# A change to a kernel

A Trainium2 kernel in raw Bass. Each change is traced through the code before it is run; then its result is given, and at the end why.

## The inputs

From the reference program:

~~~python
kernel_name = 'mk_seq_postln_d1_jaxref_r4_32d902'
_drawn_inputs = setup_inputs
def setup_inputs(seed: int=0):
    np.random.seed(seed)
    _w = jnp.asarray
    def _L0_attn_setup():
        import jax, jax.numpy as jnp
        import numpy as np
        B, N, D_IN, D_OUT, HEADS = (4, 1024, 256, 256, 16)
        D_HEAD = D_OUT // HEADS
        key = jax.random.key(seed)
        ks = jax.random.split(key, 5)
        x = jax.random.normal(ks[0], (B, N, D_IN), dtype=jnp.float32)
        s_in = 1.0 / np.sqrt(D_IN)
        s_out = 1.0 / np.sqrt(D_OUT)
        Wq = jax.random.normal(ks[1], (D_IN, D_OUT), dtype=jnp.float32) * s_in
        Wk = jax.random.normal(ks[2], (D_IN, D_OUT), dtype=jnp.float32) * s_in
        Wv = jax.random.normal(ks[3], (D_IN, D_OUT), dtype=jnp.float32) * s_in
        Wo = jax.random.normal(ks[4], (D_OUT, D_OUT), dtype=jnp.float32) * s_out
        bo = jnp.zeros((D_OUT,), dtype=jnp.float32)
        return {'x': x, 'Wq': Wq, 'Wk': Wk, 'Wv': Wv, 'Wo': Wo, 'bo': bo}
    _L0_attn_in = _L0_attn_setup()
    def _L0_ffn_setup():
        import jax, jax.numpy as jnp
        import numpy as np
        TOP_K = 2
        CAP_FACTOR = 1.25
        def _gelu(x):
            return 0.5 * x * (1.0 + jnp.tanh(jnp.sqrt(2.0 / jnp.pi) * (x + 0.044715 * x ** 3)))
        key = jax.random.key(seed)
        ks = jax.random.split(key, 6)
        B, S, D, F, E = (4, 512, 256, 1024, 8)
        return {'hidden_states': jax.random.normal(ks[0], (B, S, D), dtype=jnp.float32), 'wr': jax.random.normal(ks[1], (E, D), dtype=jnp.float32) * 0.02, 'w1': jax.random.normal(ks[2], (E, D, F), dtype=jnp.float32) * 0.02, 'b1': jnp.zeros((E, F), dtype=jnp.float32), 'w2': jax.random.normal(ks[3], (E, F, D), dtype=jnp.float32) * 0.02, 'b2': jnp.zeros((E, D), dtype=jnp.float32)}
    _L0_ffn_in = _L0_ffn_setup()
    _d = {'L0_attn_x': _L0_attn_in['x'], 'L0_attn_Wq': _L0_attn_in['Wq'], 'L0_attn_Wk': _L0_attn_in['Wk'], 'L0_attn_Wv': _L0_attn_in['Wv'], 'L0_attn_Wo': _L0_attn_in['Wo'], 'L0_attn_bo': _L0_attn_in['bo'], 'L0_ffn_wr': _L0_ffn_in['wr'], 'L0_ffn_w1': _L0_ffn_in['w1'], 'L0_ffn_b1': _L0_ffn_in['b1'], 'L0_ffn_w2': _L0_ffn_in['w2'], 'L0_ffn_b2': _L0_ffn_in['b2']}
    _x0 = _d['L0_attn_x']
    _d['L0_attn_x'] = jax.random.normal(jax.random.fold_in(jax.random.key(seed), 1), (16, 1024, 256), dtype=_x0.dtype)
    del _x0
    return _d
def setup_inputs(seed=0):
    import zlib
    import numpy as np
    out = dict(_drawn_inputs(seed))
    spreads = {'L0_attn_bo': (0.0, 0.1), 'L0_ffn_b1': (0.0, 0.306), 'L0_ffn_b2': (0.0, 0.1)}
    factors = {'L0_attn_Wq': 8.0, 'L0_attn_Wk': 8.0, 'L0_attn_Wv': 8.0, 'L0_attn_Wo': 8.0}
    for name, (base, spread) in spreads.items():
        noise = np.random.default_rng([zlib.crc32(name.encode()), seed]).standard_normal(out[name].shape)
        drawn = base * np.exp(spread * noise) if base else spread * noise
        out[name] = jnp.asarray(drawn.astype(out[name].dtype))
    for name, factor in factors.items():
        out[name] = (out[name] * factor).astype(out[name].dtype)
    return out
~~~

## The kernel

This version passes the check below. Parts that the changes do not touch are left out, as marked.

~~~python
import numpy as np
import concourse.bass as bass
from concourse import mybir
from contextlib import ExitStack
def build(nc, x, x_t, wq, wk, wv_t, wo, wo_t, bo, bo_t, wr_t, w1, b1_t, w2, b2, out):
    F = mybir.dt.float32
    R = mybir.dt.float32r
    I = mybir.dt.int32
    ALU = mybir.AluOpType
    ACT = mybir.ActivationFunctionType
    X = mybir.AxisListType.X
    NB, N, D = x.shape
    E, _, FF = w1.shape
    P = 128
    T = NB * N
    TILES = N // P
    PAIRS = TILES // 2
    DK = D // P
    FT = FF // P
    CAP = max(8, int(T * 2 // E * 1.25))
    SLOTS = E * CAP
    TCOLS = SLOTS // P
    BLK = 256
    UNITS = 4
    BT = BLK // P
    BLOCKS = CAP // BLK
    HEADS = 16
    CTX_SCALE = 1.0 / float(np.sqrt(D // HEADS)) / D
    EPS = 1e-5
    DROPPED = float(2 ** 23)
# ... lines 31 to 33 left out
    x1_dram = nc.dram_tensor("x1_rows", (T + BLK, D), F, kind="Internal").ap()
    EW = 4
    table_dram = nc.dram_tensor("slot_table", (SLOTS, EW), I, kind="Internal").ap()
# ... lines 37 to 39 left out
    table_rows = table_dram.rearrange("(p c) w -> p (c w)", p=P)
    outer = ExitStack()
    with outer:
        def sem(name):
            return outer.enter_context(nc.semaphore(name))
        def sems(name, n):
            return [sem(f"{name}{i}") for i in range(n)]
        apart = sem("apart")
        def wait_apart(eng, which, value):
            eng.wait_ge(which, value)
            eng.sem_inc(apart, 1)
        def keep(name, shape, dt=F):
            return outer.enter_context(nc.sbuf_tensor(name, shape, dt))
        ident = keep("ident", [P, P])
# ... lines 54 to 62 left out
        def load_expert(sp, e):
            sp.dma_start(w_raw[:, 0:W1].rearrange("p (k f) -> p k f", k=DK),
                         w1[e, :, :].rearrange("(k p) f -> p k f", p=P)).then_inc(w_loaded, 16)
            sp.dma_start(w_raw[:, W1:2 * W1].rearrange("p (k d) -> p k d", k=FT),
                         w2[e, :, :].rearrange("(k p) d -> p k d", p=P)).then_inc(w_loaded, 16)
        with ExitStack() as phase:
            def sb(name, shape, dt=F):
                return phase.enter_context(nc.sbuf_tensor(name, shape, dt))
            def ps(name, shape):
                return phase.enter_context(nc.psum_tensor(name, shape, F))
            DX = D + E
# ... lines 74 to 173 left out
            def batches(eng, body, peeled=1):
                for pair in range(peeled):
                    for u in range(2):
                        body(pair, u, pair == 0 and u == 0, False)
                with eng.Fori(peeled, NB // 2 - 1) as pair:
                    for u in range(2):
                        body(pair, u, False, False)
                for u in range(2):
                    body(NB // 2 - 1, u, False, u == 1)
            block_a = phase.enter_context(nc.Block())
            @block_a.sync
            def _(sp):
                def load_xt(b, k):
                    sp.dma_start(xt_raw[:, k * N:(k + 1) * N], xt_rows[b][:, k, :]).then_inc(xt_loaded, 16)
                def load_x(b, u, j):
                    two = slice(2 * j, 2 * j + 2)
                    sp.dma_start(x_raw[u][:, two, 0:D], x_rows[b].rearrange("p (t d) -> p t d", d=D)[:, two, :]).then_inc(x_loaded[u], 16)
                def column_chunks(w):
                    return w.rearrange("(k p) d -> p k d", p=P)
# ... lines 193 to 212 left out
                sp.wait_ge(pads_made, 2)
                sp.dma_start(table_rows, pad_entries[:, :, :].rearrange("p c w -> p (c w)")).then_inc(pads_stored, 16)
                for t in range(BT):
                    sp.dma_start(x1_dram[T + t * P:T + (t + 1) * P, :], zero_rows[:, :]).then_inc(pads_stored, 16)
                load_expert(sp, 0)
                sp.dma_start(b1_sb[:, :], b1_t).then_inc(bias_loaded, 16)
# ... lines 219 to 221 left out
                def rows_half(b, half):
                    return b.rearrange("p (t d) -> p t d", d=D)[:, half * TILES // 2:(half + 1) * TILES // 2, :]
                def store_alone(b, half):
                    sp.wait_ge(alone_done, 2 * b + half + 1)
                    sp.dma_start(rows_half(out_store[b], half), alone[:, half * TILES // 2:(half + 1) * TILES // 2, :]).then_inc(alone_stored, 16)
                def store_x1(b, u, half):
                    sp.wait_ge(x1_done, 2 * b + half + 1)
                    sp.dma_start(rows_half(x1_store[b], half), x1_sb[u][:, half * TILES // 2:(half + 1) * TILES // 2, 0:D]).then_inc(x1_stored[u], 16)
                def body(pair, u, x_left=True, xt_left=True, second=False):
                    b = pair * 2 + u
                    if x_left:
# ... lines 233 to 266 left out
            def _(pool):
                count = [0]
                def made(ins):
                    count[0] += 1
                    ins.then_inc(const_step, 1)
                    pool.wait_ge(const_step, count[0])
# ... lines 273 to 286 left out
                made(nc.gpsimd.tensor_copy(slot_next[:, :], slot_base[:, :]))
                made(nc.gpsimd.tensor_scalar(slot_end[:, :], slot_base[:, :], float(CAP), None, ALU.add))
                nc.gpsimd.memset(minus_half[:, :], -0.5).then_inc(consts_made, 1)
                nc.gpsimd.memset(zero_rows[:, :], 0.0).then_inc(pads_made, 1)
# ... lines 291 to 294 left out
                def norm_chain(b):
                    if not (isinstance(b, int) and b == 0):
                        pool.wait_ge(x1_done, 2 * b)
                    wait_apart(pool, mean_done, b + 1)
                    nc.gpsimd.tensor_scalar(rstd[:, :], mean_var[:, :, 1], EPS, None, ALU.add).then_inc(norm_step, 1)
                    pool.wait_ge(norm_step, 3 * b + 1)
                    nc.gpsimd.tensor_tensor(rstd[:, :], rstd[:, :], minus_half[:, :], ALU.pow).then_inc(norm_step, 1)
                    pool.wait_ge(norm_step, 3 * b + 2)
                    nc.gpsimd.tensor_tensor(nshift[:, :], mean_var[:, :, 0], rstd[:, :], ALU.mult).then_inc(norm_step, 1)
                    wait_apart(pool, norm_step, 3 * b + 3)
                    nc.gpsimd.tensor_scalar(nshift[:, :], nshift[:, :], -1.0, None, ALU.mult).then_inc(norm_ready, 1)
                def norm_again(b, u):
                    if not (isinstance(b, int) and b < 2):
                        pool.wait_ge(alone_done, 2 * b - 2)
                    nc.gpsimd.tensor_tensor(again[u][:, :], mean_var[:, :, 1], rstd[:, :], ALU.mult).then_inc(again_step, 1)
                    pool.wait_ge(again_step, 3 * b + 1)
                    nc.gpsimd.tensor_tensor(again[u][:, :], again[u][:, :], rstd[:, :], ALU.mult).then_inc(again_step, 1)
                    wait_apart(pool, again_step, 3 * b + 2)
                    nc.gpsimd.tensor_scalar(again[u][:, :], again[u][:, :], EPS, None, ALU.add).then_inc(again_step, 1)
                    pool.wait_ge(again_step, 3 * b + 3)
                    nc.gpsimd.tensor_tensor(again[u][:, :], again[u][:, :], minus_half[:, :], ALU.pow).then_inc(again_done, 1)
                def scatter(b, u):
                    wait_apart(pool, slots_ready, b + 1)
                    for t in range(TILES):
                        for c in range(2):
                            pool.indirect_dma_start(
                                out=table_dram, out_offset=bass.IndirectOffsetOnAxis(ap=where[u][:, c, t:t + 1], axis=0),
                                in_=entry[u][:, c, t, :], in_offset=None,
                                bounds_check=SLOTS - 1, oob_is_err=False).then_inc(entries_written[u], 16)
                pool.wait_ge(pads_stored, 16 * (1 + BT))
                def body(pair, u, first, last):
                    b = pair * 2 + u
                    if not first:
                        norm_chain(b - 1)
                        norm_again(b - 1, 1 - u)
                        scatter(b - 1, 1 - u)
                batches(pool, body, peeled=2)
                norm_chain(NB - 1)
                norm_again(NB - 1, 1)
                scatter(NB - 1, 1)
                for u in range(2):
                    pool.wait_ge(entries_written[u], 16 * 2 * TILES * (NB // 2))
            @block_a.scalar
            def _(act):
                def split_xt_hi(b, u, first=False):
                    act.wait_ge(xt_loaded, 32 * (b + 1))
                    if not first:
                        act.wait_ge(k_ready, PAIRS * (b - 1))
                    nc.scalar.activation(xt_hi[u], xt_raw[:, :], ACT.Copy).then_inc(xt_hi_done, 1)
                def k_softmax(b, u, o):
                    act.wait_ge(k_max_done, DK * b + o + 1)
                    nc.scalar.activation(k_exp[:, o, :], k_ps[:, :], ACT.Exp, bias=nk_max[:, u, o:o + 1],
                                         accum_out=zk[:, u, o:o + 1]).then_inc(k_exp_done, 1)
                def q_softmax(b, u, j, x_free=None):
                    act.wait_ge(q_max_done, PAIRS * b + j + 1)
                    for t in (2 * j, 2 * j + 1):
                        nc.scalar.activation(q_exp[u][:, t, :], q_ps[:, t % 2, 0:D], ACT.Exp,
                                             bias=nq_max[:, u, t:t + 1], accum_out=zq[:, u, t:t + 1]).then_inc(q_exp_done, 1)
                    if x_free is not None:
                        act.wait_ge(r_done, x_free)
                    nc.scalar.activation(x_raw[u][:, 2 * j:2 * j + 2, D:DX], q_ps[:, :, D:DX], ACT.Copy).then_inc(lx_done, 1)
                def normalize(b, u, half):
                    if half == 0:
                        act.wait_ge(norm_ready, b + 1)
                    for t in range(half * TILES // 2, (half + 1) * TILES // 2):
                        ins = nc.scalar.activation(x1_sb[u][:, t, 0:D], x1_sb[u][:, t, 0:D], ACT.Identity,
                                                   bias=nshift[:, t:t + 1], scale=rstd[:, t:t + 1])
                    ins.then_inc(x1_done, 1)
                def renormalize(b, u):
                    act.wait_ge(again_done, b + 1)
                    if not (isinstance(b, int) and b == 0):
                        act.wait_ge(alone_stored, 32 * b)
                    for half in range(2):
                        for t in range(half * TILES // 2, (half + 1) * TILES // 2):
                            ins = nc.scalar.activation(alone[:, t, :], x1_sb[u][:, t, 0:D], ACT.Copy, scale=again[u][:, t:t + 1])
                        ins.then_inc(alone_done, 1)
                def gate_exp(b):
                    act.wait_ge(gap_ready, b + 1)
                    nc.scalar.activation(gap_exp[:, :], gap[:, :], ACT.Exp).then_inc(gap_exp_done, 1)
# ... lines 374 to 380 left out
                def split_weights_hi(half):
                    if half == 0:
                        act.wait_ge(w_loaded, 32)
                        act.wait_ge(k_ready, PAIRS * NB)
                    nc.scalar.activation(w_hi[0][:, half * W1:(half + 1) * W1], w_raw[:, half * W1:(half + 1) * W1],
                                         ACT.Copy).then_inc(w_hi_done, 1)
                def body(pair, u, first, last):
                    b = pair * 2 + u
                    more = not last
                    split_next = not (isinstance(pair, int) and pair == NB // 2 - 1)
                    def kt_out(j):
                        act.wait_ge(kt_ready, PAIRS * b + j + 1)
                        if j >= 2:
                            act.wait_ge(kt_used, PAIRS * b + j - 1)
                        elif not first:
                            act.wait_ge(kt_used, PAIRS * b)
                        nc.scalar.activation(kt[:, j % 2, :], t_ps[:, j % 2, :], ACT.Copy).then_inc(kt_done, 1)
                    def qt(j):
                        act.wait_ge(qt_ready, PAIRS * b + j + 1)
                        if j >= 2:
                            act.wait_ge(o_ready, TILES * b + 2 * j - 2)
                        elif not first:
                            act.wait_ge(o_ready, TILES * b - 2 + 2 * j)
                        nc.scalar.activation(qt_hi[:, j % 2, :], t_ps[:, j % 2, :], ACT.Copy).then_inc(qt_hi_done, 1)
# ... lines 405 to 454 left out
            def _(dve):
                V = nc.vector
# ... lines 457 to 468 left out
                def split_xt_lo(b, u):
                    dve.wait_ge(xt_hi_done, b + 1)
                    V.tensor_tensor(xt_lo[u], xt_raw[:, :], xt_hi[u].bitcast(F), ALU.subtract).then_inc(xt_lo_done, 1)
# ... lines 472 to 478 left out
                def k_maximum(b, u, o):
                    dve.wait_ge(k_ready, PAIRS * b + 2 * o + 2)
                    V.reduce_max(nk_max[:, u, o:o + 1], k_ps[:, :], X, negate=True).then_inc(k_max_done, 1)
                def q_maximum(b, u, j):
                    dve.wait_ge(q_ready, PAIRS * b + j + 1)
                    V.reduce_max(nq_max[:, u, 2 * j:2 * j + 2], q_ps[:, :, 0:D], X, negate=True).then_inc(q_max_done, 1)
                for j in range(PAIRS):
                    if j == 1:
# ... lines 487 to 501 left out
                ROUTE_STEPS = 25
                def router(b, u, state):
                    logit = x1_sb[u][:, :, D:DX]
                    def step(ins):
                        ins.then_inc(route_step, 1)
                        state["k"] += 1
                        dve.wait_ge(route_step, ROUTE_STEPS * b + state["k"])
# ... lines 509 to 523 left out
                    def scale_gap():
                        dve.wait_ge(norm_ready, b + 1)
                        V.tensor_tensor(gap[:, :], gap[:, :], rstd[:, :], ALU.mult).then_inc(gap_ready, 1)
                    def ranked():
                        dve.wait_ge(rank_ready, b + 1)
                        step(V.tensor_tensor(slot[:, :, :], rank_ps, over_tiles(slot_next[:, :]), ALU.add))
                        V.tensor_tensor(slot_next[:, :], slot_next[:, :], total_ps, ALU.add)
                    def place():
                        step(V.tensor_tensor(late[:, :, :], slot[:, :, :], over_tiles(slot_end[:, :]), ALU.is_ge))
                        step(V.scalar_tensor_tensor(slot[:, :, :], late[:, :, :], DROPPED, slot[:, :, :], ALU.mult, ALU.add))
# ... lines 534 to 554 left out
                    def gates():
                        gate = entry[u][:, :, :, 2].bitcast(F)
                        dve.wait_ge(gap_exp_done, b + 1)
                        step(V.tensor_scalar(gate_sum[:, :], gap_exp[:, :], 1.0, None, ALU.add))
                        step(V.reciprocal(gate[:, 0, :], gate_sum[:, :]))
                        V.tensor_tensor(gate[:, 1, :], gap_exp[:, :], gate[:, 0, :], ALU.mult).then_inc(slots_ready, 1)
                        assert state["k"] == ROUTE_STEPS, state["k"]
                    return choose, scale_gap, ranked, place, address, gates
                def split_weights_lo(half):
                    part = slice(half * W1, (half + 1) * W1)
                    dve.wait_ge(w_hi_done, half + 1)
                    V.tensor_tensor(w_lo[0][:, part], w_raw[:, part], w_hi[0][:, part].bitcast(F), ALU.subtract).then_inc(w_split, 1)
                def statistics(b, u):
                    for t in range(TILES):
                        V.bn_stats(stats[:, t, :], x1_sb[u][:, t, 0:D]).then_inc(stats_done, 1)
                    if not (isinstance(b, int) and b == 0):
                        dve.wait_ge(again_done, b)
                    wait_apart(dve, stats_done, TILES * (b + 1))
                    for t in range(TILES):
                        ins = V.bn_aggr(mean_var[:, t, :], stats[:, t, :])
                    ins.then_inc(mean_done, 1)
                def body(pair, u, first, last):
                    b = pair * 2 + u
                    prev = pair if u == 1 else pair - 1
# ... lines 579 to 596 left out
                    dve.wait_ge(z_done, 3 * b + 2)
                    V.tensor_scalar(rzk[:, :], rzk[:, :], CTX_SCALE, None, ALU.mult).then_inc(z_done, 1)
                    if not first:
                        scale_gap()
# ... lines 601 to 620 left out
                    def qt(j):
                        dve.wait_ge(qt_hi_done, PAIRS * b + j + 1)
                        V.tensor_tensor(qt_lo[:, j % 2, :], t_ps[:, j % 2, :], qt_hi[:, j % 2, :].bitcast(F),
                                        ALU.subtract).then_inc(qt_lo_done, 1)
                    def residual(j):
                        if j == 0:
                            dve.wait_ge(lx_done, PAIRS * (b + 1))
                            if not (isinstance(pair, int) and pair == 0):
                                dve.wait_ge(x1_stored[u], 32 * pair)
                                dve.wait_ge(alone_done, 2 * b - 2)
                        for t in (2 * j, 2 * j + 1):
                            dve.wait_ge(o_ready, TILES * b + t + 1)
                            V.scalar_tensor_tensor(x1_sb[u][:, t, :], y_at[t % 2], rzq[:, t:t + 1], x_raw[u][:, t, :],
                                                   ALU.mult, ALU.add).then_inc(r_done, 1)
# ... lines 635 to 663 left out
                def plan_next(ins):
                    nonlocal steps
                    ins.then_inc(plan_step, 1)
                    steps += 1
                    dve.wait_ge(plan_step, steps)
# ... lines 669 to 680 left out
            def _(pe):
                def product(dst, a, b, start, stop):
                    nc.tensor.matmul(dst, a[0], b[0], start=start, stop=False)
                    nc.tensor.matmul(dst, a[0], b[1], start=False, stop=False)
                    return nc.tensor.matmul(dst, a[1], b[0], start=False, stop=stop)
# ... lines 686 to 690 left out
                def k_logits(b, u, j, start_of_all=False):
                    o, h = j // 2, j % 2
                    if h == 0 and not (start_of_all and o == 0):
                        pe.wait_ge(k_exp_done, DK * b + o)
                    for i in range(3 * DK):
                        k, part = i // 3, i % 3
                        w = (wk_hi, wk_hi, wk_lo)[part]
                        v = (xt_hi, xt_lo, xt_hi)[part][u]
                        ins = nc.tensor.matmul(k_ps[:, h * 512:(h + 1) * 512], w[:, k, o * P:(o + 1) * P],
                                               v[:, k * N + h * 512:k * N + (h + 1) * 512], start=(i == 0), stop=(i == 3 * DK - 1))
                    ins.then_inc(k_ready, 1)
                def q_logits(b, u, j, start_of_all=False):
                    if j == 0:
                        pe.wait_ge(xt_lo_done, b + 1)
                    if not (start_of_all and j == 0):
                        pe.wait_ge(lx_done, PAIRS * b + j)
                    for i in range(2):
                        t = 2 * j + i
                        for k in range(DK):
                            c = k * N + t * P
                            ins = product(q_ps[:, i, 0:DX], (xt_hi[u][:, c:c + P], xt_lo[u][:, c:c + P]),
                                          (wq_hi[:, k, :], wq_lo[:, k, :]), k == 0, k == DK - 1)
                    ins.then_inc(q_ready, 1)
                def rank(b):
                    pe.wait_ge(mask_ready, b + 1)
                    nc.tensor.matmul(total_ps, ones_r[:, :], mask_sum[:, :], start=True, stop=True)
                    nc.tensor.matmul(rank_ps, tri_r[:, :], mask_sum[:, :].rearrange("p (a e) -> p a e", a=1).broadcast_to([P, TILES, E]),
                                     start=True, stop=False)
                    for t in range(TILES - 1):
                        ins = nc.tensor.matmul(rank_ps[:, t + 1:TILES, :], ident_r[:, :],
                                               mask[:, t:t + 1, :].broadcast_to([P, TILES - 1 - t, E]),
                                               start=False, stop=(t == TILES - 2))
                    ins.then_inc(rank_ready, 1)
                def body(pair, u, first, last):
                    b = pair * 2 + u
                    more = not last
# ... lines 727 to 780 left out
                    def maps():
                        pe.wait_ge(g_lo_done, b + 1)
                        for o in range(DK):
                            for i in range(DK):
                                ins = product(m_ps[o], (g_hi[:, i, o * P:(o + 1) * P], g_lo[:, i, o * P:(o + 1) * P]),
                                              (wvo_hi[:, i, :], wvo_lo[:, i, :]), i == 0, i == DK - 1)
                        ins.then_inc(m_ready, 1)
                    def q_next(j):
                        if more:
                            q_logits(b + 1, 1 - u, j)
                    def k_next(j):
                        if more:
                            k_logits(b + 1, 1 - u, j)
# ... lines 794 to 833 left out
                for i in range(DK):
                    for o in range(DK):
                        ins = nc.tensor.matmul(m_ps[i], wv_in[:, o, i * P:(i + 1) * P], wo_in[:, o, :],
                                               start=(o == 0), stop=(o == DK - 1))
                ins.then_inc(wvo_ready, 1)
# ... lines 839 to 841 left out
        with ExitStack() as phase:
            def sb(name, shape, dt=F):
                return phase.enter_context(nc.sbuf_tensor(name, shape, dt))
            def ps(name, shape):
                return phase.enter_context(nc.psum_tensor(name, shape, F))
            w_hi[1] = sb("w_hi1", [P, 2 * DK * FF], R)
            w_lo[1] = sb("w_lo1", [P, 2 * DK * FF], R)
            table_in = sb("table_in", [P, TCOLS, EW], I)
            table = sb("table", [P, BT + TCOLS + 2 * BT, EW], I)
            pick_idx, base_idx, put_idx = (sb(f"{n}_idx", [P, BT], I) for n in ("pick", "base", "put"))
            gate = sb("gate", [P, BT, 2])
            part = sb("part", [P, BT])
# ... lines 854 to 856 left out
            sb("spare", [P, 32])
            rows = sb("rows", [P, BT, D])
            xt_hi, xt_lo = sb("bt_hi", [P, DK, BLK], R), sb("bt_lo", [P, DK, BLK], R)
            h_hi = sb("h_hi", [P, UNITS, 2 * BLK], R)
            h_lo = sb("h_lo", [P, UNITS, 2 * BLK], R)
            b2_sb = sb("b2_sb", [P, E * D])
            y_raw = sb("y_raw", [P, BT, D])
            y = sb("y", [P, BT, D])
            x1_next = sb("x1_next", [P, BT, D])
            base = sb("base", [P, BT, D])
            h_ps = ps("h_ps", [P, UNITS, 2 * BLK])
            y_ps = ps("y_ps", [P, BT, D])
            t_ps = ps("tb_ps", [P, 2 * BLK])
            table_loaded, table_padded = sem("table_loaded"), sem("table_padded")
            idx_ready, gathered = sem("idx_ready"), sem("gathered")
            put_done, put_ready = sem("put_done"), sem("put_ready")
            next_done, base_done, base_loaded = sem("next_done"), sem("base_done"), sem("base_loaded")
            var_done, root_done = sem("var_done"), sem("root_done")
            sum_step, pick_ready, base_ready, gate_ready = sem("sum_step"), sem("pick_ready"), sem("base_ready"), sem("gate_ready")
            xt_ready, bt_hi_done, bt_lo_done = sem("xt_ready"), sem("bt_hi_done"), sem("bt_lo_done")
            h_ready, gelu_done, h_hi_done, h_lo_done, h_used = (
                sem("h_ready"), sem("gelu_done"), sem("h_hi_done"), sem("h_lo_done"), sem("h_used"))
            y_raw_done, y_done, b2_loaded = sem("y_raw_done"), sem("y_done"), sem("b2_loaded")
            STEPS = 6
            block_b = phase.enter_context(nc.Block())
            def blocks_of(eng, e):
                return (eng.value_load(plan[0:1, bass.ds(e, 1)], min_val=5, max_val=BLOCKS),
                        eng.value_load(plan[0:1, bass.ds(e + E, 1)], min_val=0, max_val=(E - 1) * BLOCKS))
            def all_blocks(eng):
                return eng.value_load(plan[0:1, 2 * E:2 * E + 1], min_val=5 * E, max_val=E * BLOCKS)
            def experts(eng, body, between=None, first_body=None):
                with eng.Fori(0, E // 2) as half:
                    for eu in range(2):
                        if between is not None:
                            between(half, eu)
                        blocks, before = blocks_of(eng, half * 2 + eu)
                        if first_body is not None:
                            first_body(before, half * 2 + eu, eu)
                        with eng.Fori(0 if first_body is None else 1, blocks) as block:
                            body(before + block, half * 2 + eu, eu)
            def column(n, w):
                return table[:, bass.ds(n * BT, BT), w]
            @block_b.sync
            def _(sp):
                sp.dma_start(table_in[:, :, :].rearrange("p c w -> p (c w)"), table_rows).then_inc(table_loaded, 16)
                sp.dma_start(b2_sb[:, :], b2.rearrange("(a e) d -> a (e d)", a=1).broadcast_to([P, E * D])).then_inc(b2_loaded, 16)
                with sp.Fori(0, E - 1) as e:
                    sp.wait_ge(w_split, 2 + 8 * 2 * e)
                    load_expert(sp, e + 1)
            @block_b.gpsimd
            def _(pool):
                G = nc.gpsimd
                G.memset(table[:, 0:BT, :], 0).then_inc(table_padded, 1)
                G.memset(table[:, BT + TCOLS:, :], 0).then_inc(table_padded, 1)
                G.memset(minus_half[:, :], -0.5).then_inc(table_padded, 1)
                pool.wait_ge(table_padded, 3)
                for w in range(2):
                    G.iota(table[:, 0:BT, w], pattern=[[P, BT]], base=T, channel_multiplier=1).then_inc(table_padded, 1)
                    G.iota(table[:, BT + TCOLS:, w].rearrange("p (a t) -> p a t", t=BT), pattern=[[0, 2], [P, BT]], base=T, channel_multiplier=1).then_inc(table_padded, 1)
                pool.wait_ge(table_padded, 7)
                pool.wait_ge(table_loaded, 16)
                EC = CAP // P
                G.tensor_copy(table[:, BT:BT + EC, :], table_in[:, 0:EC, :]).then_inc(table_padded, 1)
                pool.wait_ge(table_padded, 8)
                def gather(n):
                    pool.wait_ge(next_done, n)
                    wait_apart(pool, pick_ready, n + 1)
                    for t in range(BT):
                        pool.indirect_dma_start(
                            out=rows[:, t, :], out_offset=None, in_=x1_dram,
                            in_offset=bass.IndirectOffsetOnAxis(ap=pick_idx[:, t:t + 1], axis=0)).then_inc(gathered, 16)
                def root(n):
                    pool.wait_ge(var_done, n + 1)
                    G.tensor_tensor(rstd[:, :], rstd[:, :], minus_half[:, :], ALU.pow).then_inc(root_done, 1)
                def take_up_sums(n):
                    pool.wait_ge(base_done, n + 1)
                    wait_apart(pool, base_ready, n + 1)
                    for t in range(BT):
                        pool.indirect_dma_start(
                            out=base[:, t, :], out_offset=None, in_=out_dram,
                            in_offset=bass.IndirectOffsetOnAxis(ap=base_idx[:, t:t + 1], axis=0),
                            bounds_check=T - 1, oob_is_err=False).then_inc(base_loaded, 16)
                def put(n):
                    wait_apart(pool, y_done, n + 1)
                    for t in range(BT):
                        pool.indirect_dma_start(
                            out=out_dram, out_offset=bass.IndirectOffsetOnAxis(ap=put_idx[:, t:t + 1], axis=0),
                            in_=y[:, t, :], in_offset=None,
                            bounds_check=T - 1, oob_is_err=False).then_inc(put_done, 16)
                G.tensor_copy(put_idx[:, :], table[:, 0:BT, 0]).then_inc(table_padded, 1)
                G.tensor_copy(pick_idx[:, :], table[:, BT:2 * BT, 0]).then_inc(pick_ready, 1)
                pool.wait_ge(y_raw_done, 1)
                wait_apart(pool, table_padded, 9)
                pool.indirect_dma_start(
                    out=out_dram, out_offset=bass.IndirectOffsetOnAxis(ap=put_idx[:, 0:1], axis=0),
                    in_=y_raw[:, 0, :], in_offset=None,
                    bounds_check=T - 1, oob_is_err=False).then_inc(put_done, 16)
                wait_apart(pool, pick_ready, 1)
                for t in range(BT):
                    pool.indirect_dma_start(
                        out=rows[:, t, :], out_offset=None, in_=x1_dram,
                        in_offset=bass.IndirectOffsetOnAxis(ap=pick_idx[:, t:t + 1], axis=0)).then_inc(gathered, 16)
                for e in range(1, E):
                    before = pool.value_load(plan[0:1, E + e:E + e + 1], min_val=5 * e, max_val=e * BLOCKS)
                    G.tensor_copy(table[:, bass.ds(before * BT + BT, EC), :],
                                  table_in[:, e * EC:(e + 1) * EC, :]).then_inc(table_padded, 1)
                    pool.wait_ge(table_padded, 9 + e)
                def first_body(n, e, eu):
                    gather(n + 1)
                    root(n)
                    put(n)
                    pool.wait_ge(put_done, 16 * BT * (n + 1) + 16)
                    take_up_sums(n)
                def body(n, e, eu):
                    gather(n + 1)
                    root(n)
                    take_up_sums(n)
                    put(n)
# ... lines 975 to 978 left out
                pool.wait_ge(put_done, 16 * BT * (total + 1) + 16)
                pool.wait_ge(gathered, 16 * BT * (total + 1))
            @block_b.scalar
            def _(act):
                def split_hi(n):
                    act.wait_ge(xt_ready, n + 1)
                    nc.scalar.activation(xt_hi[:, :, :].rearrange("p k n -> p (k n)"), t_ps[:, :], ACT.Copy).then_inc(bt_hi_done, 1)
                def lay_base(n):
                    act.wait_ge(sum_step, STEPS * n + 1)
                    act.wait_ge(next_done, n + 1)
                    nc.scalar.activation(base[:, :, :], x1_next[:, :, :], ACT.Copy).then_inc(base_done, 1)
                def keep_rows(n):
                    if not (isinstance(n, int) and n == 0):
                        act.wait_ge(base_done, n)
                    act.wait_ge(gathered, 16 * BT * (n + 1))
                    nc.scalar.activation(x1_next[:, :, :], rows[:, :, :], ACT.Copy).then_inc(next_done, 1)
                split_hi(0)
                keep_rows(0)
                def body(n, e, eu, late_base=0):
                    for g in range(UNITS):
                        wait_apart(act, h_ready, n * UNITS + g + 1)
                        for i in range(2):
                            half = h_ps[:, g, i * BLK:(i + 1) * BLK]
                            nc.scalar.activation(half, half, ACT.Gelu_apprx_tanh,
                                                 bias=b1_sb[:, bass.ds(e * FT + 2 * g + i, 1)]).then_inc(gelu_done, 1)
                        act.wait_ge(gelu_done, n * FT + 2 * g + 2)
                        nc.scalar.activation(h_hi[:, g, :], h_ps[:, g, :], ACT.Copy).then_inc(h_hi_done, 1)
                        if g == late_base:
                            lay_base(n)
                    split_hi(n + 1)
                    keep_rows(n + 1)
                with act.Fori(0, E // 2) as half:
                    for eu in range(2):
                        e = half * 2 + eu
                        blocks, before = blocks_of(act, e)
                        body(before, e, eu)
                        body(before + 1, e, eu, 2)
                        with act.Fori(2, blocks) as block:
                            body(before + block, e, eu)
            @block_b.vector
            def _(dve):
                V = nc.vector
                V.memset(base[:, :, :], 0.0)
                V.memset(y_raw[:, :, :], 0.0).then_inc(y_raw_done, 1)
                def split_lo(n):
                    dve.wait_ge(bt_hi_done, n + 1)
                    V.tensor_tensor(xt_lo[:, :, :].rearrange("p k n -> p (k n)"), t_ps[:, :],
                                    xt_hi[:, :, :].rearrange("p k n -> p (k n)").bitcast(F), ALU.subtract).then_inc(bt_lo_done, 1)
                def pick(n):
                    V.tensor_copy(pick_idx[:, :], column(n + 1, 0)).then_inc(pick_ready, 1)
                def gates(n):
                    V.tensor_copy(gate[:, :, :], table[:, bass.ds(n * BT, BT), 2:4].bitcast(F)).then_inc(gate_ready, 1)
                    dve.wait_ge(gate_ready, n + 1)
                    V.tensor_scalar(part[:, :], gate[:, :, 1], -1.0, 1.0, ALU.mult, ALU.add).then_inc(put_ready, 1)
                def add_up(n):
                    dve.wait_ge(y_raw_done, n + 1)
                    dve.wait_ge(put_ready, n + 1)
                    if not (isinstance(n, int) and n == 0):
                        dve.wait_ge(base_loaded, 16 * BT * n)
                    for t in range(BT):
                        ins = V.scalar_tensor_tensor(y_raw[:, t, :], y_raw[:, t, :], gate[:, t, 0:1], base[:, t, :],
                                                     ALU.mult, ALU.add)
                    ins.then_inc(sum_step, 1)
                def base_of(n):
                    V.tensor_copy(base_idx[:, :], column(n + 1, 1)).then_inc(base_ready, 1)
                def spread(n):
                    dve.wait_ge(sum_step, STEPS * n + 1)
                    for t in range(BT):
                        ins = V.bn_stats(stats[:, t, :], y_raw[:, t, :])
                    ins.then_inc(sum_step, 1)
                    wait_apart(dve, sum_step, STEPS * n + 2)
                    for t in range(BT):
                        ins = V.bn_aggr(mean_var[:, t, :], stats[:, t, :])
                    ins.then_inc(sum_step, 1)
                    dve.wait_ge(sum_step, STEPS * n + 3)
                    V.tensor_scalar(rstd[:, :], mean_var[:, :, 1], EPS, None, ALU.add).then_inc(var_done, 1)
                    V.tensor_tensor(mean[:, :], mean_var[:, :, 0], gate[:, :, 1], ALU.mult).then_inc(sum_step, 1)
                def factors(n):
                    dve.wait_ge(root_done, n + 1)
                    V.tensor_tensor(rstd[:, :], rstd[:, :], gate[:, :, 1], ALU.mult).then_inc(sum_step, 1)
                    dve.wait_ge(sum_step, STEPS * n + 5)
                    V.tensor_tensor(rstd[:, :], rstd[:, :], part[:, :], ALU.add).then_inc(sum_step, 1)
                def finish_rows(n):
                    dve.wait_ge(sum_step, STEPS * n + 6)
                    wait_apart(dve, put_done, 16 * BT * n + 16)
                    V.tensor_copy(put_idx[:, :], column(n, 0))
                    for t in range(BT):
                        ins = V.tensor_scalar(y[:, t, :], y_raw[:, t, :], mean[:, t:t + 1], rstd[:, t:t + 1], ALU.subtract, ALU.mult)
                    ins.then_inc(y_done, 1)
                split_lo(0)
                dve.wait_ge(b2_loaded, 16)
                dve.wait_ge(table_padded, 9 + E - 1)
                pick(1)
                gates(0)
                CH = 2 * DK * FF // 8
                def body(n, e, eu, turn=None, split=False):
                    late = turn == 1
                    if not late:
# ... lines 1077 to 1079 left out
                    for g in range(UNITS):
                        dve.wait_ge(h_hi_done, n * UNITS + g + 1)
                        V.tensor_tensor(h_lo[:, g, :], h_ps[:, g, :], h_hi[:, g, :].bitcast(F), ALU.subtract).then_inc(h_lo_done, 1)
                        if late and g == 1:
                            add_up(n)
# ... lines 1085 to 1102 left out
                    wait_apart(dve, h_used, (n + 1) * UNITS)
                    V.tensor_tensor(y_raw[:, :, :], y_ps[:, :, :],
                                    b2_sb[:, bass.ds(e * D, D)].rearrange("p (a d) -> p a d", a=1).broadcast_to([P, BT, D]),
                                    ALU.add).then_inc(y_raw_done, 1)
                def expert(half, eu, last):
                    e = half * 2 + eu
                    blocks, before = blocks_of(dve, e)
                    for turn in range(4):
                        body(before + turn, e, eu, turn, not last)
                    with dve.Fori(4, blocks) as block:
                        body(before + block, e, eu)
# ... lines 1114 to 1116 left out
                expert(E // 2 - 1, 0, False)
                expert(E // 2 - 1, 1, True)
                total = all_blocks(dve)
                add_up(total)
                spread(total)
                factors(total)
                finish_rows(total)
            @block_b.tensor
            def _(pe):
                def transpose_rows(n):
                    pe.wait_ge(gathered, 16 * BT * (n + 1))
                    for k in range(DK):
                        for t in range(BT):
                            c = k * BLK + t * P
                            ins = nc.tensor.transpose(t_ps[:, c:c + P], rows[:, t, k * P:(k + 1) * P], ident[:, :])
                    ins.then_inc(xt_ready, 1)
                transpose_rows(0)
                def between(half, eu):
                    wait_apart(pe, w_split, 2 + 16 * (half * 2 + eu))
                def body(n, e, eu):
                    def up(g):
                        if g == 0:
                            pe.wait_ge(bt_lo_done, n + 1)
                        for f in (2 * g, 2 * g + 1):
                            for i in range(3 * DK):
                                k, part = i // 3, i % 3
                                w = (w_hi, w_hi, w_lo)[part][eu]
                                v = (xt_hi, xt_lo, xt_hi)[part]
                                c = k * FF + f * P
                                ins = nc.tensor.matmul(h_ps[:, g, (f % 2) * BLK:(f % 2 + 1) * BLK], w[:, c:c + P], v[:, k, :],
                                                       start=(i == 0), stop=(i == 3 * DK - 1))
                        ins.then_inc(h_ready, 1)
                    def down(g):
                        pe.wait_ge(h_lo_done, n * UNITS + g + 1)
                        if g == 0:
                            pe.wait_ge(y_raw_done, n + 1)
                        for f in (2 * g, 2 * g + 1):
                            c = W1 + f * D
                            for t in range(BT):
                                h = (f % 2) * BLK + t * P
                                for part in range(3):
                                    w = (w_hi, w_hi, w_lo)[part][eu]
                                    v = (h_hi, h_lo, h_hi)[part]
                                    ins = nc.tensor.matmul(y_ps[:, t, :], v[:, g, h:h + P], w[:, c:c + D],
                                                           start=(f == 0 and t == 0 and part == 0),
                                                           stop=(f == FT - 1 and t == BT - 1 and part == 2),
                                                           skip_group_check=True)
                        ins.then_inc(h_used, 1)
                    up(0)
                    up(1)
                    up(2)
                    up(3)
                    down(0)
                    transpose_rows(n + 1)
                    down(1)
                    down(2)
                    down(3)
                experts(pe, body, between)
def kernel(L0_attn_x, L0_attn_Wq, L0_attn_Wk, L0_attn_Wv, L0_attn_Wo, L0_attn_bo,
# ... lines 1176 to 1179 left out
    NB, N, D = x.shape
    P, TILES = 128, N // 128
    E, FF = L0_ffn_b1.shape
# ... lines 1183 to 1194 left out
    args = [nc.dram_tensor(f"in_{n}", a.shape, mybir.dt.from_np(a.dtype), kind="ExternalInput").ap() for n, a in arrays.items()]
    out = nc.dram_tensor("out", (NB, N, D), mybir.dt.float32, kind="ExternalOutput").ap()
# ... lines 1197 to 1200 left out
~~~

## The check

Each version is built for the chip and then run in the instruction-level simulator with its race detector on. The run must end, and the outputs must be finite and agree with the reference within bounds. A version can fail by a data race, a semaphore race, a deadlock, NaN or inf, wrong values, a read of memory that it has not written, or a refusal by the build. The simulator fills memory that was never written with NaN and refuses most reads of bytes that still belong to an earlier tile.

## Change 1, to the kernel above

~~~diff
--- before.py
+++ after.py
@@ -313,9 +313,9 @@
                     nc.gpsimd.tensor_scalar(again[u][:, :], again[u][:, :], EPS, None, ALU.add).then_inc(again_step, 1)
                     pool.wait_ge(again_step, 3 * b + 3)
                     nc.gpsimd.tensor_tensor(again[u][:, :], again[u][:, :], minus_half[:, :], ALU.pow).then_inc(again_done, 1)
-                def scatter(b, u):
+                def scatter(b, u, tiles=range(TILES)):
                     wait_apart(pool, slots_ready, b + 1)
-                    for t in range(TILES):
+                    for t in tiles:
                         for c in range(2):
                             pool.indirect_dma_start(
                                 out=table_dram, out_offset=bass.IndirectOffsetOnAxis(ap=where[u][:, c, t:t + 1], axis=0),
@@ -327,11 +327,12 @@
                     if not first:
                         norm_chain(b - 1)
                         norm_again(b - 1, 1 - u)
-                        scatter(b - 1, 1 - u)
+                        scatter(b - 1, 1 - u, range(TILES - 2 if last else TILES))
                 batches(pool, body, peeled=2)
                 norm_chain(NB - 1)
+                scatter(NB - 2, 0, range(TILES - 2, TILES))
+                scatter(NB - 1, 1)
                 norm_again(NB - 1, 1)
-                scatter(NB - 1, 1)
                 for u in range(2):
                     pool.wait_ge(entries_written[u], 16 * 2 * TILES * (NB // 2))
             @block_a.scalar
@@ -878,6 +879,8 @@
                 sem("h_ready"), sem("gelu_done"), sem("h_hi_done"), sem("h_lo_done"), sem("h_used"))
             y_raw_done, y_done, b2_loaded = sem("y_raw_done"), sem("y_done"), sem("b2_loaded")
             STEPS = 6
+            WARM = 24
+            EC = CAP // P
             block_b = phase.enter_context(nc.Block())
             def blocks_of(eng, e):
                 return (eng.value_load(plan[0:1, bass.ds(e, 1)], min_val=5, max_val=BLOCKS),
@@ -898,7 +901,10 @@
                 return table[:, bass.ds(n * BT, BT), w]
             @block_b.sync
             def _(sp):
-                sp.dma_start(table_in[:, :, :].rearrange("p c w -> p (c w)"), table_rows).then_inc(table_loaded, 16)
+                flat_table = table_in[:, :, :].rearrange("p c w -> p (c w)")
+                first = EC * EW
+                sp.dma_start(flat_table[:, 0:first], table_rows[:, 0:first]).then_inc(table_loaded, 16)
+                sp.dma_start(flat_table[:, first:], table_rows[:, first:]).then_inc(table_loaded, 16)
                 sp.dma_start(b2_sb[:, :], b2.rearrange("(a e) d -> a (e d)", a=1).broadcast_to([P, E * D])).then_inc(b2_loaded, 16)
                 with sp.Fori(0, E - 1) as e:
                     sp.wait_ge(w_split, 2 + 8 * 2 * e)
@@ -906,6 +912,11 @@
             @block_b.gpsimd
             def _(pool):
                 G = nc.gpsimd
+                pool.wait_ge(table_loaded, 16)
+                for t in range(BT):
+                    pool.indirect_dma_start(
+                        out=rows[:, t, :], out_offset=None, in_=x1_dram,
+                        in_offset=bass.IndirectOffsetOnAxis(ap=table_in[:, t, 0:1], axis=0)).then_inc(gathered, 16)
                 G.memset(table[:, 0:BT, :], 0).then_inc(table_padded, 1)
                 G.memset(table[:, BT + TCOLS:, :], 0).then_inc(table_padded, 1)
                 G.memset(minus_half[:, :], -0.5).then_inc(table_padded, 1)
@@ -914,13 +925,11 @@
                     G.iota(table[:, 0:BT, w], pattern=[[P, BT]], base=T, channel_multiplier=1).then_inc(table_padded, 1)
                     G.iota(table[:, BT + TCOLS:, w].rearrange("p (a t) -> p a t", t=BT), pattern=[[0, 2], [P, BT]], base=T, channel_multiplier=1).then_inc(table_padded, 1)
                 pool.wait_ge(table_padded, 7)
-                pool.wait_ge(table_loaded, 16)
-                EC = CAP // P
                 G.tensor_copy(table[:, BT:BT + EC, :], table_in[:, 0:EC, :]).then_inc(table_padded, 1)
                 pool.wait_ge(table_padded, 8)
                 def gather(n):
                     pool.wait_ge(next_done, n)
-                    wait_apart(pool, pick_ready, n + 1)
+                    wait_apart(pool, pick_ready, n)
                     for t in range(BT):
                         pool.indirect_dma_start(
                             out=rows[:, t, :], out_offset=None, in_=x1_dram,
@@ -944,18 +953,13 @@
                             in_=y[:, t, :], in_offset=None,
                             bounds_check=T - 1, oob_is_err=False).then_inc(put_done, 16)
                 G.tensor_copy(put_idx[:, :], table[:, 0:BT, 0]).then_inc(table_padded, 1)
-                G.tensor_copy(pick_idx[:, :], table[:, BT:2 * BT, 0]).then_inc(pick_ready, 1)
                 pool.wait_ge(y_raw_done, 1)
                 wait_apart(pool, table_padded, 9)
                 pool.indirect_dma_start(
                     out=out_dram, out_offset=bass.IndirectOffsetOnAxis(ap=put_idx[:, 0:1], axis=0),
                     in_=y_raw[:, 0, :], in_offset=None,
                     bounds_check=T - 1, oob_is_err=False).then_inc(put_done, 16)
-                wait_apart(pool, pick_ready, 1)
-                for t in range(BT):
-                    pool.indirect_dma_start(
-                        out=rows[:, t, :], out_offset=None, in_=x1_dram,
-                        in_offset=bass.IndirectOffsetOnAxis(ap=pick_idx[:, t:t + 1], axis=0)).then_inc(gathered, 16)
+                pool.wait_ge(table_loaded, 32)
                 for e in range(1, E):
                     before = pool.value_load(plan[0:1, E + e:E + e + 1], min_val=5 * e, max_val=e * BLOCKS)
                     G.tensor_copy(table[:, bass.ds(before * BT + BT, EC), :],
@@ -1130,6 +1134,8 @@
                             c = k * BLK + t * P
                             ins = nc.tensor.transpose(t_ps[:, c:c + P], rows[:, t, k * P:(k + 1) * P], ident[:, :])
                     ins.then_inc(xt_ready, 1)
+                for i in range(WARM):
+                    nc.tensor.matmul(h_ps[:, 0, 0:P], ident[:, :], ident[:, :], start=True, stop=True)
                 transpose_rows(0)
                 def between(half, eu):
                     wait_apart(pe, w_split, 2 + 16 * (half * 2 + eu))
~~~

### Trace

1. The diff, in order.
   - `scatter` gains a `tiles` argument; it touches `where`, `entry`, `table_dram` and `entries_written[u]`.
   - In the Pool `body` the last trip scatters TILES - 2 tiles. The tail does `norm_chain(NB - 1)`, the two left-over tiles of NB - 2, `scatter(NB - 1, 1)`, then `norm_again(NB - 1, 1)`.
   - `WARM = 24` and `EC = CAP // P` are defined in the outer scope of the second phase.
   - SP loads `table_in` with two DMAs instead of one, both incrementing `table_loaded` by 16.
   - Pool waits `table_loaded` >= 16 at its start and gathers block 0 with offsets from `table_in`; the later wait and the local `EC` go.
   - `gather(n)` waits `pick_ready` >= n rather than n + 1.
   - The Pool copy into `pick_idx`, its wait and the old first gather go; a wait `table_loaded` >= 32 is added before the loop over experts.
   - PE issues 24 matmuls into `h_ps[:, 0, 0:P]` from `ident`.

2. Sizes. NB = 16, N = 1024, D = 256, so TILES = 8 and T = 16384. CAP = int(4096 * 1.25) = 5120, EC = 40, SLOTS = 40960, TCOLS = 320, BT = 2. `first` = 40 * 4 = 160 words out of 1280 per partition. The two DMA pieces are words 0 to 159 and 160 to 1279: disjoint, and together the whole tile.

3. Scatter counts. `last` is true only in `body(NB // 2 - 1, 1, False, True)`, so b = 15 and the short call is `scatter(14, 0, range(6))`: 12 DMAs. The tail adds tiles 6 and 7: 4 DMAs on `entries_written[0]`, making the usual 16. The final wait, 16 * 2 * 8 * 8 = 2048 for each u, is still met exactly. Could `entry[0]` be overwritten before the late tiles are read? Batch 16 would be the next user of buffer 0 and does not exist; batch 15 uses buffer 1. `slots_ready` >= 15 is already met at the second call. This closes.

4. Could moving `norm_again(15, 1)` behind `scatter(15, 1)` make a cycle? The scatter waits `slots_ready` >= 16, which DVE's `gates` gives after `gap_exp_done` >= 16, from `gate_exp(15)` on ScalarE. `renormalize(15)` on ScalarE waits `again_done` >= 16, now given after the scatter. A cycle needs ScalarE to put `renormalize(15)` ahead of `gate_exp(15)`. The order of that tail is in left-out lines, so it stays undecided. The inputs of `norm_again`, `mean_var` and `rstd`, have no printed rewriter until the second phase.

5. The block-0 offsets. The old code copied `table[:, BT:2 * BT, 0]`, itself a copy of `table_in[:, 0:2, 0]`, into `pick_idx`. The new offsets `table_in[:, t, 0:1]` with t = 0, 1 are the same int32 words, one per partition. They lie in the first 160 words, so the first DMA must have landed before they are read. The line meant to ensure this is `pool.wait_ge(table_loaded, 16)`.

6. Does that wait identify the first DMA? SP issues these lines back to back, with no wait between:
   `sp.dma_start(flat_table[:, 0:first], ...).then_inc(table_loaded, 16)`
   `sp.dma_start(flat_table[:, first:], ...).then_inc(table_loaded, 16)`
   Both are in flight at once. Each has 128 partitions in its slowest dim, so k = 16 engines each add 1 to the semaphore. The DMA page of the Trainium skill says completion is not FIFO per issuing engine, and that with two DMAs in flight on one semaphore a lower count may be filled by early completions of the second. For example, 15 engines done with the first DMA and one engine done with both gives 16 while one share of the first has not landed. Value 16 can thus be reached by different sets of increments.

7. Does another line order the two? The first DMA's landing is waited on nowhere by SP before the second is issued, and Pool's wait feeds nothing back to SP. Before the change there was one DMA and the wait asked for its full 16. `pool.wait_ge(table_loaded, 32)` asks for both and is sound, but it stands after the first gather and after `G.tensor_copy(table[:, BT:BT + EC, :], table_in[:, 0:EC, :])`. Both of those rest on the value 16 alone.

8. Comparison with the printed waits that stay. `w_loaded` gets two DMAs of 16, and `act.wait_ge(w_loaded, 32)` asks for both. `gathered` is raised by 32 per block, and `gather(n)` is issued after `next_done` >= n, whose producer waited for the earlier 32. `pads_stored` is awaited at 16 * (1 + BT), its full total. None of these asks for a partial sum of unordered DMAs; the new wait for 16 out of 32 does. The finding is a semaphore race on `table_loaded`, with a possible early read of `table_in` behind it.

9. `pick_ready`. The Pool increment is gone, so DVE's `pick(1)` gives 1, and `gather(1)` waits 1 where it waited 2 before. `gather(n + 1)` waits n + 1, matching the count of picks. For the first rewrite of `rows`, `pick(1)` follows `split_lo(0)`, which follows `bt_hi_done` 1 and `xt_ready` 1, so the block-0 transposes have read `rows`; `next_done` >= 1 covers ScalarE's copy. The first gather no longer uses `pick_idx`, so `pick(1)` has no reader of it to wait for. DVE's waits before later picks are in left-out lines.

10. `table_padded`. Three memsets, four iotas and one copy give 8, the `put_idx` copy gives 9, then 9 + e up to 16. These counts and waits are unchanged. The loop over e = 1..7 reads `table_in` columns 40 to 319 behind `table_loaded` >= 32, the full total.

11. Warm-up matmuls. Operands are the fp32 `ident`, 128 by 128, kept from the first phase; the output is 128 fp32 columns, inside bank g = 0 of `h_ps`, at 2 KiB per g. `up(0)` later writes the same bank from PE with `start=(i == 0)`. The TensorE page says matmuls start and complete in program order, so the overwrite is ordered, and ScalarE reads only after `h_ready`. `transpose_rows(0)` writes `t_ps`, another tensor. Nothing is wrong here.

12. Names. `EC` now comes from the enclosing scope and is defined before the blocks; Pool and SP both use it. `first` on SP is local to that function.

13. Weighing. The `table_loaded` wait is wrong by structure on every schedule: two unordered DMAs raise one semaphore, and a wait asks for half the sum. A detector of waits that different increments can meet should report it at the start of the second phase. The tail reorder could only fail through an unseen ScalarE order. The main doubt is whether the detector treats two DMAs from one SP queue as ordered; the skill gives no such order. The forecast is a semaphore race.

Verdict before the run: it fails with a semaphore race (chance of passing: 17 in 100).

### Result

The version failed with a semaphore race.

~~~text
SemaphoreRace: Pool (I-4641) waits for semaphore $169 table_loaded >= 16, which can be met by SP (I-4614) (incremented it to 16) and also by SP (I-4615) (incremented it to 32): on hardware the wait may pass after either.
~~~

## Trying a fix

Step 6 found this fault: in the message, Pool I-4641 is the wait `table_loaded` >= 16, and SP I-4614 and I-4615 are the two table loads. A repair must give the second piece its own semaphore; making SP wait between them would serialize the split.

~~~diff
--- before.py
+++ after.py
@@ -870,4 +870,5 @@
             t_ps = ps("tb_ps", [P, 2 * BLK])
             table_loaded, table_padded = sem("table_loaded"), sem("table_padded")
+            rest_loaded = sem("rest_loaded")
             idx_ready, gathered = sem("idx_ready"), sem("gathered")
             put_done, put_ready = sem("put_done"), sem("put_ready")
@@ -905,5 +906,5 @@
                 first = EC * EW
                 sp.dma_start(flat_table[:, 0:first], table_rows[:, 0:first]).then_inc(table_loaded, 16)
-                sp.dma_start(flat_table[:, first:], table_rows[:, first:]).then_inc(table_loaded, 16)
+                sp.dma_start(flat_table[:, first:], table_rows[:, first:]).then_inc(rest_loaded, 16)
                 sp.dma_start(b2_sb[:, :], b2.rearrange("(a e) d -> a (e d)", a=1).broadcast_to([P, E * D])).then_inc(b2_loaded, 16)
                 with sp.Fori(0, E - 1) as e:
@@ -960,5 +961,5 @@
                     in_=y_raw[:, 0, :], in_offset=None,
                     bounds_check=T - 1, oob_is_err=False).then_inc(put_done, 16)
-                pool.wait_ge(table_loaded, 32)
+                pool.wait_ge(rest_loaded, 16)
                 for e in range(1, E):
                     before = pool.value_load(plan[0:1, E + e:E + e + 1], min_val=5 * e, max_val=e * BLOCKS)
~~~

Each semaphore now has one DMA and one wait for its full 16, so only the first load can satisfy the early wait, and the copies for later experts follow the second load. The patch costs one more semaphore; number 169 leaves room below 256 if allocation continues upward. The remaining doubt is the tail reorder of step 4, which rests on left-out ScalarE lines, although the reported run reached the second phase's wait. Chance of passing: 83 in 100.

The patched version failed with a data race.

~~~text
RaceCondition: Single-core race (core 0)
WRITE(y_raw) without proper synchronization with prior op READ(y_raw) that updates put_done to 16, but this WRITE only waited on put_done >= 0. The prior op is SDMA packets on SWDGE queue 0 (qPoolDynamic) engines 0,1,2,3,4,5,6,7,8,9,10,11,12,13,14,15 (#258 on engine 0).
Prior Instruction I-4663 :  PL DMACopy out=[dt.float32@out_set:[[256, 16384], [1, 256]]] in=[dt.float32@y_raw_set:[[512, 128], [1, 256]], dt.int32@put_idx_set:[[2, 128], [1, 1]], R[Pool_val_16383_4661]] queue=qPoolDynamic mode=Copy oob_is_err=False cce_op=AluOpType.bypass single_packet=False ant_dge_precooked=False  update:S[put_done]+=16
[cut]
~~~

### A second try, on top of the first

The `table_loaded` fault no longer shows; a fault it hid does. In the message, cut at its end, I-4663 is the priming put that reads `y_raw[:, 0, :]` and raises `put_done` to 16; a write of `y_raw` waited for 0. The likely writer is DVE at the end of block 0. Before the change, Pool issued this put and then the first gather on one queue, so in each ring the gather's writes followed the put's reads, and `gathered` carried that order through PE to DVE. Change 1 moved the gather ahead of the put. DVE's `table_padded` wait shows the put issued, not its reads finished. A repair must supply the put's completion. A DVE wait for `put_done` >= 16 before `pick(1)` keeps the early gather and leaves Pool's copies free.

~~~diff
--- before.py
+++ after.py
@@ -1073,4 +1073,5 @@
                 split_lo(0)
                 dve.wait_ge(b2_loaded, 16)
+                dve.wait_ge(put_done, 16)
                 dve.wait_ge(table_padded, 9 + E - 1)
                 pick(1)
~~~

DVE reaches every block body only after the full 16 of the priming put, so its reads of `y_raw` have ended. The put needs `y_raw_done` 1, which DVE gives earlier, so no cycle arises. Later puts follow `y_done`, which DVE gives after this wait, so they cannot satisfy it. Another order that the old gather carried could still be missing in left-out lines, and the tail reorder of step 4 remains a smaller risk. Chance of passing: 86 in 100.

The patched version passed the check.

The pass confirms the two repairs together. The second run showed the `table_loaded` message gone; the patched version was not run on a chip. The two patches cure both faults and keep the split load and early gather. The second orders more than it must: `pick(1)`, `gates(0)` and so `gather(1)` now wait for the priming put, though a wait just before block 0's first new write of `y_raw` should do (not run).

The second try named the wrong writer. `finish_rows(0)` reads `y_raw` before the end of block 0 overwrites it, and its own wait asks for `put_done` >= 16, so that last write does not fit the message's 0. The write that fits is the one in place in `add_up(0)`, which comes earlier; its call for block 0 is in left-out lines. The "must" in each try is also too strict: an SP wait between the two loads would order their increments, and the completion of a later DMA in the put's rings can prove the put's reads, as the old gather did.

## Why change 1 failed

For the first fault, the rule is that an increment which a wait does not count must be ordered after the wait, or after the increments that the wait counts. The second load's increment was ordered after neither. Before the change one DMA loaded the table, so 16 was its full count.

The second fault has another rule: a DMA's source may be rewritten only after something shows that its reads have ended; its issue does not show that. Within one ring a later packet's write comes after an earlier packet's read. The old first gather stood behind the priming put and so carried that proof for `y_raw`; issued ahead of it, the gather says nothing of the put.

A chip would be exposed to the first fault too: the Trainium skill's page "DMA: Bandwidth & Descriptors" reports stale data on trn2 from this sharing. Here the gather, or the copy into `table`, could use offsets that have not landed (not run). The second fault is milder: the priming put's offsets come from the `iota` with `base=T`, and its `bounds_check` is T - 1 with `oob_is_err=False`, so none of its rows is meant to land and that race by itself should change no output value (not run). The wait still orders the put's reads before the write.

The trace in hindsight. Step 6 decided the first failure, with steps 7 and 8. The result settles the doubt in step 13: the detector does not treat the increments of these two DMAs from SP's queue as ordered.

The trace missed the second fault. Step 9 followed `rows` and `pick_idx` when the first gather moved, but did not ask what that gather had ordered for `y_raw` and the priming put. Steps 4 and 9 left doubts that rested on left-out lines, about the ScalarE tail and DVE's waits before later picks; the patched version passed with both parts of the change in place, so neither led to a failure in the check.

To carry over. When one DMA load is split so that a consumer can start after the first piece, check that no wait asks for part of a semaphore's sum while both pieces are in flight. Give a piece that is waited for alone its own semaphore, or order the other piece's increment after the wait or after the increments that the wait counts. When a DMA is moved ahead of another on its queue, check also which orders its completion had carried for the one it used to follow.
